# A change to a kernel

A Trainium2 kernel in raw Bass. Each change is traced through the code before it is run; then its result is given, and at the end why.

## The inputs

The reference program's inputs, by name, type and shape:

~~~text
x: float32 [3125, 128]
src: int32 [100000]
dst: int32 [100000]
L0_gnn_kernel: float32 [128, 128]
L0_gnn_kernel_attention: float32 [256, 1]
L1_gnn_Wm1: float32 [256, 256]
L1_gnn_bm1: float32 [256]
L1_gnn_Wm2: float32 [256, 256]
L1_gnn_bm2: float32 [256]
L1_gnn_Wm3: float32 [256, 128]
L1_gnn_bm3: float32 [128]
L1_gnn_Wn1: float32 [256, 256]
L1_gnn_bn1: float32 [256]
L1_gnn_Wn2: float32 [256, 128]
L1_gnn_bn2: float32 [128]
~~~

## The kernel

This version passes the check below. Parts that the changes do not touch are left out, as marked.

~~~python
import concourse.bass as bass
from concourse import mybir
from contextlib import ExitStack
P = 128
N = 3125
D = 128
H = 256
E = 100000
NBLK, BLK = 25, 125
TILES = 784
QROWS, QTILES = 112, 7
ACT_TILES = 4
REAL_ROWS = E // (QTILES * P)
REST = E - REAL_ROWS * QTILES * P
PAD_DST = N
LOAD_ROWS = ((0, 96), (96, REAL_ROWS))
ROW_PARTS = ((0, 112), (112, BLK))
WIN = 25
SBLK, SW = 5, 625
WM = WIN * SBLK
ROWS_A = 16
NWIN = N // WIN
WPB = BLK // WIN
GATHERED = 2
HEAD = GATHERED + 1
TPT = 2
RING = 4
KEYS = TILES + 6
HEADS = 3
STAGES = 3
ROWS_AT = HEADS + 1
PACK = 1024
PR = 4
BPT = 4
TURNS_A = (NBLK - 1) // BPT
BANK_BLKS = 3
CH = -(-NBLK // BANK_BLKS)
CUT_CH = 5
PROB_CUT = CUT_CH * BANK_BLKS * BLK
BANKS_AT = (0, 0, 0, 0, 1, 1, 1, 2, 2, 2)
PROB_CUTS = ((0, PROB_CUT), (PROB_CUT, N))
WEIGH_AT = (2, 4)
LEAKY_AT = (3, 4)
SHIFT_AT = 2
EXP_AT = 0
LOW_AT = 1
CAP_AT = 4
GT = 4
GE = GT * P
GROUPS = TILES // GT
GW = 42
GWM = 3 * GW
GUN = 4
NPAD = N + 1 + GW
STEPS = (N + GW) // GW + 1
EPS_ALPHA = 1e-07
EPS_LN = 1e-05
SLOPE = 0.2
CLIP = 2.0
fp32 = mybir.dt.float32
f32r = mybir.dt.float32r
bf16 = mybir.dt.bfloat16
i32 = mybir.dt.int32
i16 = mybir.dt.int16
ALU = mybir.AluOpType
ACT = mybir.ActivationFunctionType
AX = mybir.AxisListType
def bounded(value, low, high):
    return value.with_bounds(min_val=low, max_val=high)
class Counted:
    def __init__(self, ctx, nc, name):
        self.sem = ctx.enter_context(nc.semaphore(name))
        self.n = 0
    def inc(self, instruction, by=1):
        instruction.then_inc(self.sem, by)
        self.n += by
        return self.n
def index_tables(nc, src, dst, x, w0, att, T, scr_tile, scr_dst, scr_win, scr_pass, scr_eye, table_b):
    with ExitStack() as ctx:
        def sb(name, shape, dt):
            return ctx.enter_context(nc.sbuf_tensor(name, shape, dt))
        EL = QTILES * P
# ... lines 83 to 115 left out
        KB = 3
        psK = [ctx.enter_context(nc.psum_tensor(f"psK{i}", [P, 512], fp32)) for i in range(KB)]
        psT = [ctx.enter_context(nc.psum_tensor(f"psT{i}", [P, 512], fp32)) for i in range(4)]
        keys_read = ctx.enter_context(nc.semaphore("keys_read"))
        w_in = ctx.enter_context(nc.semaphore("w_in"))
        x_in = ctx.enter_context(nc.semaphore("x_in"))
        k_turned = ctx.enter_context(nc.semaphore("k_turned"))
        k_copied = ctx.enter_context(nc.semaphore("k_copied"))
        ka_done = ctx.enter_context(nc.semaphore("ka_done"))
        wk_ready = ctx.enter_context(nc.semaphore("wk_ready"))
        a1b_ready = ctx.enter_context(nc.semaphore("a1b_ready"))
        x_turned = ctx.enter_context(nc.semaphore("x_turned"))
        x_copied = ctx.enter_context(nc.semaphore("x_copied"))
        h_done = ctx.enter_context(nc.semaphore("h_done"))
        h_copied = ctx.enter_context(nc.semaphore("h_copied"))
        s1_done = ctx.enter_context(nc.semaphore("s1_done"))
        s1_copied = ctx.enter_context(nc.semaphore("s1_copied"))
        iota_done = ctx.enter_context(nc.semaphore("iota_done"))
        dst_edges_in = ctx.enter_context(nc.semaphore("dst_edges_in"))
        src_edges_in = ctx.enter_context(nc.semaphore("src_edges_in"))
        padded = ctx.enter_context(nc.semaphore("padded"))
        keys_ready = ctx.enter_context(nc.semaphore("keys_ready"))
        keys_turned = ctx.enter_context(nc.semaphore("keys_turned"))
        tile_range = ctx.enter_context(nc.semaphore("tile_range"))
        range_out = ctx.enter_context(nc.semaphore("range_out"))
        range_back = ctx.enter_context(nc.semaphore("range_back"))
        dst16_ready = ctx.enter_context(nc.semaphore("dst16_ready"))
        dst16_out = ctx.enter_context(nc.semaphore("dst16_out"))
        windows_ready = ctx.enter_context(nc.semaphore("windows_ready"))
        groups_ready = ctx.enter_context(nc.semaphore("groups_ready"))
        windows_out = ctx.enter_context(nc.semaphore("windows_out"))
        tables_out = ctx.enter_context(nc.semaphore("tables_out"))
        tables_back = ctx.enter_context(nc.semaphore("tables_back"))
        passes_done = ctx.enter_context(nc.semaphore("passes_done"))
        step_done = Counted(ctx, nc, "step_done")
        eye_ready = ctx.enter_context(nc.semaphore("eye_ready"))
        eye_out = ctx.enter_context(nc.semaphore("eye_out"))
        zpad_ready = ctx.enter_context(nc.semaphore("zpad_ready"))
        zpad_out = ctx.enter_context(nc.semaphore("zpad_out"))
# ... lines 155 to 178 left out
        def _(sp):
# ... lines 180 to 200 left out
            for a, z in ROW_PARTS:
                sp.dma_start(scr_eye.rearrange("(k p) n -> p k n", p=BLK)[a:z, :, :], eye[a:z, :, :]).then_inc(eye_out, 16)
            sp.wait_ge(dst16_ready, 1)
            sp.dma_start(scr_dst.rearrange("(q n) -> q n", n=EL), dst16[:, :]).then_inc(dst16_out, 16)
# ... lines 205 to 222 left out
        def _(dve):
            def step(ins):
                dve.wait_ge(step_done.sem, step_done.inc(ins))
# ... lines 226 to 269 left out
            dve.wait_ge(wk_ready, 2)
            dve.tensor_scalar(a1b[:, :], onesf[:, :], wk[:, D:D + 1], None, ALU.mult).then_inc(a1b_ready, 1)
            dve.wait_ge(keys_read, ACT_TILES)
            step(dve.tensor_copy(T.row_keys[:, 0, :], T.edge_keys[:, 0, :]))
# ... lines 274 to 316 left out
        def _(act):
# ... lines 318 to 326 left out
            for k in range(ACT_TILES):
                act.wait_ge(keys_turned, k + 1)
                act.activation(T.edge_keys[:, :, 0:TILES].rearrange("p c (q k) -> p c q k", k=QTILES)[:, :, :, k],
                               psK[k % KB][:, 0:4 * QROWS].rearrange("p (c q) -> p c q", c=4), ACT.Copy).then_inc(keys_read, 1)
            for b in range(NBLK):
# ... lines 332 to 340 left out
def attention(nc, T, scr_eye, wm1, bm1, table_a, table_b):
    with ExitStack() as ctx:
        def sb(name, shape, dt):
            return ctx.enter_context(nc.sbuf_tensor(name, shape, dt))
        def sem(name):
            return ctx.enter_context(nc.semaphore(name))
        W2 = D + 1
        SWE, WME = SW + 1, WM + 1
        HALF = SWE // 2
        xn = T.x1
        hx, s1r = T.hx, T.s1r
        cnt = sb("cnt", [P, 2, N], fp32)
        pr = sb("pr", [BLK, PR, N], fp32)
        acc = sb("acc", [BLK, NBLK, W2], fp32)
        head_m = sb("head_m", [P, HEADS, WME, HEAD], bf16)
        head_n = sb("head_n", [P, HEADS, GATHERED, SWE], bf16)
        third_n = sb("third_n", [P, HEADS, SWE], bf16)
        ring_m = sb("ring_m", [P, RING, WME, TPT], bf16)
        ring_n = sb("ring_n", [P, RING, TPT, SWE], bf16)
        block_keys = sb("block_keys", [P, 2, 2 * KEYS], i16)
        row_at = sb("row_at", [P, ROWS_AT, GATHERED], i32)
        caps = sb("caps", [BLK, 2], fp32)
        stage = sb("stage", [P, STAGES, SWE], fp32)
        psC = [ctx.enter_context(nc.psum_tensor(f"psC{i}", [P, 2, 512], fp32)) for i in range(2)]
        psO = [ctx.enter_context(nc.psum_tensor(f"psO{i}", [P, 512], fp32)) for i in range(2)]
        psX = ctx.enter_context(nc.psum_tensor("psX", [P, 512], fp32))
        psD = ctx.enter_context(nc.psum_tensor("psD", [P, 512], fp32))
        banks = [psO[0], psO[1], psX, psD]
        NB = 3
        PAIRS = -(-NBLK // 2)
        DM = 4
        DCUTS = -(-WIN // DM)
        ones = sb("ones_t", [WIN, P], fp32)
        mask = sb("mask", [P, WIN], fp32)
        node_has = sb("node_has", [WIN, NWIN], fp32)
        node_inv = sb("node_inv", [WIN, NWIN], fp32)
        spread = pr[0:WIN, 2, :].rearrange("p (m w) -> p m w", m=WIN)
        a_st = pr[:, 3, 0:NB * 2 * H].rearrange("p (s b h) -> p s b h", s=NB, b=2)
        rest = pr[:, 3, NB * 2 * H:2 * NB * 2 * H].rearrange("p (s b h) -> p s b h", s=NB, b=2)
        b_st = cnt[0:BLK, 1, 0:NB * 3 * H].bitcast(bf16).rearrange("p (s b c h) -> p s b c h", s=NB, b=2, c=3)
        w = cnt[:, 1, NB * 3 * H:NB * 3 * H + 2 * H]
        b1 = cnt[:, 1, NB * 3 * H + 2 * H:NB * 3 * H + 3 * H]
        cleared = sem("cleared")
        caps_ready = sem("caps_ready")
        head_ready = sem("head_ready")
        head_free = sem("head_free")
        row_ready = sem("row_ready")
        third_ready = sem("third_ready")
        gathered = [[sem(f"row_in{i}_{k}") for k in range(GATHERED)] for i in range(HEADS)]
        ring_ready = [sem(f"ring_ready{i}") for i in range(TPT)]
        keys_shifted = sem("keys_shifted")
        ring_free = sem("ring_free")
        window_summed = sem("window_summed")
        bank_read = sem("bank_read")
        stage_out = [sem(f"stage_out{i}") for i in range(STAGES)]
        sp_order = sem("sp_order_a")
        pool_order = sem("pool_order_a")
        low_ready = sem("low_ready")
        capped_ready = sem("capped_ready")
        leaky_ready = sem("leaky_ready")
# ... lines 401 to 423 left out
        def chunk(c):
            return list(range(c * BANK_BLKS, min(NBLK, (c + 1) * BANK_BLKS)))
        def pair(g):
            return list(range(2 * g, min(NBLK, 2 * g + 2)))
        def pairs_of(c):
            return [g for g in range(PAIRS) if 0 <= c < CH and pair(g)[-1] // BANK_BLKS == c]
        def some_nodes(c):
            return c * DM, min(WIN, (c + 1) * DM)
        def chunks_at(v, u):
            in_pair = (v % 2) * WPB + u
            start = sum(BANKS_AT[:in_pair])
            return range(start, start + BANKS_AT[in_pair]) if v >= 0 else ()
        def blocks(eng, body):
            for v in range(-1, TURNS_A * BPT):
                body(0, v)
        def window_loads(eng, tag):
            regs = [eng.alloc_register(f"{tag}_win{i}") for i in range(WPB)]
            def load(t, v, a, z):
                eng.reg_load(regs[a % WPB:a % WPB + z - a], T.win_tab[0:1, bass.ds(t * (BPT * WPB) + (v + 1) * WPB + a, z - a)])
            def tiles(u):
                packed = eng.snap(regs[u], min_val=1, max_val=PACK * TILES)
                first = eng.snap(packed >> 10, min_val=0, max_val=TILES - 1)
                end = eng.snap(packed & (PACK - 1), min_val=1, max_val=TILES)
                return first, end
            return load, tiles
# ... lines 449 to 453 left out
            def body(t, v):
                for u in range(WPB):
                    first, end = tiles(u)
                    head(t, v, u, first)
                    with eng.Fori(first + HEAD, end, TPT) as n:
                        n = bounded(n, HEAD, TILES - 1 + HEAD)
                        now = eng.snap(turn, min_val=1, max_val=10**6)
                        tile(n, now, now & (RING - 1), t, v, u)
                        eng.reg_add(turn, turn, 1)
                    after(t, v, u)
                    if u == 1:
                        load(t, v, 2, 4)
                    if u == 3:
                        load(t, v, 4, 5)
                        load(t, v, 5, 7)
            return body
        @block.sync
        def _(sp):
            for s in range(STAGES):
                sp.sem_inc(stage_out[s], 32)
            def body(t, v):
                for u in range(WPB):
                    w = (v + 1) * WPB + u
                    if u == 0:
                        sp.wait_ge(prob_ready, (t * BPT + v + 2) * 2)
                        sp.sem_inc(sp_order, 1)
                    sp.wait_ge(bank_read, t * (BPT * WPB) + w + 3)
                    sp.sem_inc(sp_order, 1)
                    sp.dma_start(cnt[u * WIN:u * WIN + ROWS_A, (v + 1) % 2, :], stage[0:ROWS_A * SBLK, w % STAGES, 0:SW]).then_inc(stage_out[w % STAGES], 16)
                    sp.dma_start(cnt[u * WIN + ROWS_A:(u + 1) * WIN, (v + 1) % 2, :], stage[ROWS_A * SBLK:WM, w % STAGES, 0:SW]).then_inc(stage_out[w % STAGES], 16)
# ... lines 484 to 502 left out
        def _(pool):
            def clear():
                pool.memset(pr[:, 0, :], 0.0).then_inc(cleared, 1)
                pool.memset(hx[:, 0, :], 0.0).then_inc(cleared, 1)
                pool.memset(acc[:, :, :], 0.0).then_inc(cleared, 1)
                pool.wait_ge(cleared, 3)
                pool.sem_inc(prob_ready, 4)
            def pick():
                pool.memset(ones[:, :], 1.0).then_inc(mask_ready, 1)
                pool.memset(mask[:, :], 1.0).then_inc(mask_ready, 1)
                pool.wait_ge(mask_ready, 2)
                pool.affine_select(out=mask[:, :], in_=mask[:, :], compare_op=ALU.is_ge, fill=0.0, base=0,
                                   pattern=[[-SBLK, WIN]], channel_multiplier=1).then_inc(mask_ready, 1)
                pool.wait_ge(mask_ready, 3)
                pool.affine_select(out=mask[:, :], in_=mask[:, :], compare_op=ALU.is_ge, fill=0.0, base=SBLK - 1,
                                   pattern=[[SBLK, WIN]], channel_multiplier=-1).then_inc(mask_ready, 1)
            regs = [pool.alloc_register(f"pool_win{i}") for i in range(WPB)]
            def rows_of(w, u):
                first = pool.snap(pool.snap(regs[u % WPB], min_val=0, max_val=PACK * TILES) >> 10, min_val=0, max_val=TILES - 1)
                pool.tensor_copy(row_at[:, w % ROWS_AT, :], T.edge_keys[:, 1, bass.ds(first, GATHERED)]).then_inc(row_ready, 1)
            pool.reg_load(regs[0:1], T.win_tab[0:1, 0:1])
            rows_of(0, 0)
            def body(t, v):
                made = t * (BPT * WPB) + (v + 1) * WPB + 1
                pool.reg_load(regs[1:WPB], T.win_tab[0:1, bass.ds(made, WPB - 1)])
                pool.reg_load(regs[0:1], T.win_tab[0:1, bass.ds(made + WPB - 1, 1)])
                for u in range(WPB):
                    w = (v + 1) * WPB + u
                    pool.wait_ge(row_ready, t * (BPT * WPB) + w + 1)
                    pool.wait_ge(head_free, t * (BPT * WPB) + w + 1)
                    pool.sem_inc(pool_order, 1)
                    for s in range(GATHERED):
                        pool.indirect_dma_start(head_n[:, w % HEADS, s, :], None, scr_eye,
                                                bass.IndirectOffsetOnAxis(ap=row_at[:, w % ROWS_AT, s:s + 1], axis=0)).then_inc(gathered[w % HEADS][s], 16)
                    rows_of(w + 1, u + 1)
                    if v == -1 and u == 1:
                        clear()
                    if v == 0 and u == 0:
                        pick()
            blocks(pool, body)
            pool.wait_ge(chunk_done, CH + TURNS_A * 2 * CH)
            pool.wait_ge(spread_ready, 4)
            pool.tensor_tensor(spread, node_inv[:, :].rearrange("p (o w) -> p o w", o=1).broadcast_to([WIN, WIN, NWIN]),
                               T.ident[0:WIN, 0:WIN].rearrange("p (m o) -> p m o", o=1).broadcast_to([WIN, WIN, NWIN]), ALU.mult).then_inc(spread_ready, 1)
            for g in range(PAIRS):
                s, i = g % NB, len(pair(g))
                pool.wait_ge(part_ready[1], g + 1)
                pool.tensor_tensor(rest[:, s, 0:i, :], rest[:, s, 0:i, :], b_st[:, s, 0:i, 1, :], ALU.subtract).then_inc(rest_ready[1], 1)
        @block.tensor
        def _(pe):
            pe.sem_inc(head_free, HEADS)
            pe.sem_inc(window_summed, HEADS)
            pe.sem_inc(ring_free, RING)
            pe.sem_inc(chunk_done, CH)
            def sum_chunk(t, v, c):
                n = (v // 2) * CH + c
                if c in (0, CUT_CH):
                    pe.wait_ge(prob_ready, (t * BPT + 2 * (v // 2)) * 2 + (5 if c == 0 else 6))
                pe.wait_ge(chunk_added, t * (2 * CH) + n + (1 if t == 0 else 1 + len(banks) - 2))
                bank = banks[n % len(banks)] if t == 0 else psO[n % 2]
                first = (v // 2) * 2
                for a, b in enumerate(chunk(c)):
                    for k in range(2):
                        last = pe.matmul(bank[0:BLK, a * W2:(a + 1) * W2], pr[:, (first + k) % PR, b * BLK:(b + 1) * BLK],
                                         hx[:, bass.ds(t * BPT + first + k, 1), 0:W2].rearrange("p o w -> p (o w)"), start=(k == 0), stop=(k == 1))
                last.then_inc(chunk_done, 1)
            def head(t, v, u, first):
                w = (v + 1) * WPB + u
                bank = psC[w % 2]
                for c in chunks_at(v, u):
                    sum_chunk(t, v, c)
                pe.wait_ge(bank_read, t * (BPT * WPB) + w + 1)
                pe.wait_ge(head_ready, t * (BPT * WPB) + w + 1)
                for s in range(GATHERED):
                    pe.wait_ge(gathered[w % HEADS][s], 16 * (w // HEADS) + 16)
                    for k in range(2):
                        last = pe.matmul(bank[0:WME, k, 0:HALF], head_m[:, w % HEADS, :, s], head_n[:, w % HEADS, s, k * HALF:(k + 1) * HALF],
                                         start=(s == 0), stop=True, skip_group_check=True)
                last.then_inc(head_free, 1)
            def tile(n, now, slot, t, v, u):
                bank = psC[((v + 1) * WPB + u) % 2]
                for s in range(TPT):
                    pe.wait_ge(ring_ready[s], now)
                    for k in range(2):
                        last = pe.matmul(bank[0:WME, k, 0:HALF], ring_m[:, bass.ds(slot, 1), :, s].rearrange("p o m -> p (o m)"),
                                         ring_n[:, bass.ds(slot, 1), s, k * HALF:(k + 1) * HALF].rearrange("p o n -> p (o n)"),
                                         start=False, stop=True, skip_group_check=True)
                last.then_inc(ring_free, 1)
            def after(t, v, u):
                w = (v + 1) * WPB + u
                pe.wait_ge(third_ready, t * (BPT * WPB) + w + 1)
                for k in range(2):
                    last = pe.matmul(psC[w % 2][0:WME, k, 0:HALF], head_m[:, w % HEADS, :, GATHERED], third_n[:, w % HEADS, k * HALF:(k + 1) * HALF],
                                     start=False, stop=True, skip_group_check=True)
                last.then_inc(window_summed, 1)
            blocks(pe, windows(pe, "pe", head, tile, after))
            pe.wait_ge(mask_ready, 4)
            pe.wait_ge(bank_read, NWIN + 2)
            pe.wait_ge(chunk_added, 2 * TURNS_A * CH + len(banks))
            pe.matmul(psD[0:WIN, 0:NWIN], mask[0:WM, :], T.edges_of[0:WM, :], start=True, stop=True).then_inc(nodes_summed, 1)
            for c in range(2):
                sum_chunk(TURNS_A, 0, c)
            pe.wait_ge(loaded, 32)
# ... lines 606 to 632 left out
        def _(act):
            act.sem_inc(bank_read, 2)
            def exp(b):
                slot = pr[:, (b + 1) % PR, :]
                act.wait_ge(capped_ready, b + 1)
                act.activation(slot, slot, ACT.Exp, bias=caps[:, 1:2], scale=-1.0).then_inc(exp_ready, 1)
            def body(t, v):
                slot = pr[:, (v + 2) % PR, :]
                b = t * BPT + v + 1
                for u in range(WPB):
                    w = (v + 1) * WPB + u
                    act.wait_ge(window_summed, t * (BPT * WPB) + w + 1 + HEADS)
                    act.wait_ge(stage_out[w % STAGES], 32 * (w // STAGES) + 32)
                    act.activation(stage[0:WME, w % STAGES, :].rearrange("p (k n) -> p k n", k=2), psC[w % 2][0:WME, :, 0:HALF], ACT.Copy,
                                   accum_out=T.edges_of[0:WME, bass.ds(t * (BPT * WPB) + w, 1)]).then_inc(bank_read, 1)
                    if u == EXP_AT and v >= 0:
                        exp(v)
                    if u == LOW_AT:
                        if v >= 0:
                            act.wait_ge(chunk_done, t * (2 * CH) + (v // 2) * CH + CH)
                        else:
                            act.wait_ge(caps_ready, 2)
                        act.activation(slot, s1r[0:BLK, :], ACT.Relu, bias=T.s2_low[:, bass.ds(b, 1)], scale=SLOPE).then_inc(low_ready, 1)
                    if u == CAP_AT:
                        act.wait_ge(leaky_ready, (t * BPT + v + 2) * 2)
                        act.activation(slot, slot, ACT.Relu, bias=caps[:, 0:1], scale=-1.0).then_inc(capped_ready, 1)
            blocks(act, body)
# ... lines 660 to 689 left out
        def _(dve):
            def step(ins):
                dve.wait_ge(chain.sem, chain.inc(ins))
            dve.memset(caps[:, 0:1], 2.0 * CLIP).then_inc(caps_ready, 1)
            dve.memset(caps[:, 1:2], CLIP).then_inc(caps_ready, 1)
            dve.sem_inc(chunk_added, len(banks))
            dve.tensor_copy(block_keys[:, 0, :], T.row_keys[:, :, :].rearrange("p c n -> p (c n)")).then_inc(keys_shifted, 1)
            def add_chunk(t, v, c):
                n = (v // 2) * CH + c
                blks = chunk(c)
                dve.wait_ge(chunk_done, t * (2 * CH) + n + 1 + CH)
                part = acc[:, blks[0]:blks[-1] + 1, :]
                bank = banks[n % len(banks)] if t == 0 else psO[n % 2]
                dve.tensor_tensor(part, bank[0:BLK, 0:len(blks) * W2].rearrange("p (b w) -> p b w", w=W2),
                                  part, ALU.add).then_inc(chunk_added, 1)
            def leaky(t, v, part):
                cols = slice(*PROB_CUTS[part])
                slot = pr[:, (v + 2) % PR, cols]
                if part == 0:
                    dve.wait_ge(low_ready, t * BPT + v + 2)
                dve.scalar_tensor_tensor(slot, s1r[0:BLK, cols], T.s2_up[:, bass.ds(t * BPT + v + 1, 1)], slot, ALU.add, ALU.max).then_inc(leaky_ready, 1)
            def weigh(t, v, part):
                slot = pr[:, (v + 1) % PR, slice(*PROB_CUTS[part])]
                if part == 0:
                    for s in range(STAGES):
                        stored = ((t * BPT + v + 1) * WPB - 1 - s) // STAGES + 1
                        dve.wait_ge(stage_out[s], 32 * stored + 32)
                    dve.wait_ge(exp_ready, t * BPT + v + 1)
                dve.tensor_tensor(slot, slot, cnt[0:BLK, v % 2, slice(*PROB_CUTS[part])], ALU.mult).then_inc(prob_ready, 1)
            def shift_keys(v):
                dve.tensor_scalar(block_keys[:, (v + 2) % 2, :], block_keys[:, (v + 1) % 2, :], -float(WM * WPB), None, ALU.add).then_inc(keys_shifted, 1)
            def hot_rows(at, n, v, u, tiles):
                keys = block_keys[:, (v + 1) % 2, bass.ds(n + (n & 1) * (KEYS - 1), tiles)].rearrange("p (o s) -> p o s", o=1)
                iota = T.iota_m if tiles == TPT else T.iota_h
                return dve.tensor_tensor(at, iota[:, u, :, :], keys.broadcast_to([P, WME, tiles]), ALU.is_equal)
            def head(t, v, u, first):
                w = (v + 1) * WPB + u
                if u == 0:
                    dve.wait_ge(keys_shifted, t * BPT + v + 2)
                dve.wait_ge(window_summed, t * (BPT * WPB) + w + 1)
                hot_rows(head_m[:, w % HEADS, :, :], first, v, u, HEAD).then_inc(head_ready, 1)
                dve.tensor_scalar(third_n[:, w % HEADS, :], T.iota_n[:, :],
                                  T.edge_keys[:, 1, bass.ds(first + GATHERED, 1)], None, ALU.is_equal).then_inc(third_ready, 1)
            def tile(n, now, slot, t, v, u):
                dve.wait_ge(ring_free, now)
                hot_rows(ring_m[:, bass.ds(slot, 1), :, :].rearrange("p o m s -> p (o m) s"), n, v, u, TPT)
                for s in range(TPT):
                    dve.tensor_scalar(ring_n[:, bass.ds(slot, 1), s, :].rearrange("p o n -> p (o n)"), T.iota_n[:, :],
                                      T.edge_keys[:, 1, bass.ds(n + s, 1)], None, ALU.is_equal).then_inc(ring_ready[s], 1)
            def after(t, v, u):
                if v >= 0 and u in WEIGH_AT:
                    weigh(t, v, WEIGH_AT.index(u))
                if u in LEAKY_AT:
                    leaky(t, v, LEAKY_AT.index(u))
                if u == SHIFT_AT:
                    shift_keys(v)
                summed = (v, u - 1) if u else (v - 1, WPB - 1)
                for c in chunks_at(*summed):
                    add_chunk(t, summed[0], c)
# ... lines 749 to 751 left out
            dve.wait_ge(nodes_summed, 1)
            dve.tensor_scalar(node_has[:, :], psD[0:WIN, 0:NWIN], 1.0, None, ALU.min).then_inc(spread_ready, 1)
            dve.tensor_scalar(node_inv[:, :], psD[0:WIN, 0:NWIN], 1.0, None, ALU.max).then_inc(spread_ready, 1)
            dve.wait_ge(spread_ready, 2)
            dve.reciprocal(node_inv[:, :], node_inv[:, :]).then_inc(spread_ready, 1)
# ... lines 757 to 760 left out
            def sums(c):
# ... lines 762 to 764 left out
                den = T.den[:, blks[0]:blks[-1] + 1]
                step(dve.tensor_scalar(den, acc[:, blks[0]:blks[-1] + 1, D], EPS_ALPHA, None, ALU.add))
                step(dve.reciprocal(den, den))
                for b in blks:
# ... lines 769 to 775 left out
                step(last)
                dve.tensor_scalar(den, T.mv[:, blks[0]:blks[-1] + 1, 1], EPS_LN, None, ALU.add).then_inc(var_ready, 1)
            def normalise(c):
                blks = chunk(c)
                dve.wait_ge(std_ready, c + 1)
                den = T.den[:, blks[0]:blks[-1] + 1]
                step(dve.reciprocal(den, T.std[:, blks[0]:blks[-1] + 1]))
                for b in blks:
                    last = dve.tensor_scalar(xn[:, b, :], xn[:, b, :], T.mv[:, b, 0:1], T.den[:, b:b + 1], ALU.subtract, ALU.mult)
                last.then_inc(rows_ready, 1)
            def tables(g):
                s, i = g % NB, len(pair(g))
                dve.wait_ge(ab_done, g + 1)
                if g >= NB:
                    dve.wait_ge(a_out[s], 32 * (g // NB))
                dve.tensor_tensor(a_st[:, s, 0:i, :], psC[g % 2][0:BLK, 0, 0:i * H].rearrange("p (b h) -> p b h", h=H),
                                  b1[0:BLK, :].rearrange("p (o h) -> p o h", o=1).broadcast_to([BLK, i, H]), ALU.add).then_inc(a_ready, 1)
                dve.wait_ge(part_ready[0], g + 1)
                if g >= NB:
                    dve.wait_ge(part_ready[2], g - NB + 1)
                dve.tensor_tensor(rest[:, s, 0:i, :], psC[g % 2][0:BLK, 1, 0:i * H].rearrange("p (b h) -> p b h", h=H), b_st[:, s, 0:i, 0, :], ALU.subtract).then_inc(rest_ready[0], 1)
# ... lines 797 to 803 left out
class Update:
    CB = 4
    def __init__(self, nc, ctx, T, out, ps1, ps2, psA):
        def sb(name, shape, dt):
            return ctx.enter_context(nc.sbuf_tensor(name, shape, dt))
        def sem(name):
            return ctx.enter_context(nc.semaphore(name))
        self.T, self.out = T, out
        self.cuts = [(a * BLK, min(NBLK, a + self.CB) * BLK) for a in range(0, NBLK, self.CB)]
        CW = self.CB * BLK
# ... lines 814 to 833 left out
    def sync(self, sp):
        T = self.T
        rows = self.out.rearrange("(b n) f -> n b f", b=NBLK)
        for c, (a, z) in enumerate(self.cuts):
            sp.wait_ge(self.rows_ready, c + 1)
            for p0, p1 in ROW_PARTS:
                sp.dma_start(rows[p0:p1, a // BLK:z // BLK, :], T.x1[p0:p1, a // BLK:z // BLK, :]).then_inc(self.out_done, 16)
        sp.wait_ge(self.out_done, 32 * len(self.cuts))
    def tensor(self, pe):
        T, cuts, psM, psU, psV, msg, u1 = self.T, self.cuts, self.psM, self.psU, self.psV, self.msg, self.u1
        CUTS = len(cuts)
# ... lines 845 to 872 left out
    def scalar(self, act):
        T, cuts = self.T, self.cuts
        CUTS = len(cuts)
# ... lines 876 to 888 left out
    def vector(self, dve):
        T, cuts, psM, psV = self.T, self.cuts, self.psM, self.psV
        CUTS = len(cuts)
        def step(ins):
            dve.wait_ge(self.chain.sem, self.chain.inc(ins))
        for c in range(CUTS + 4):
            if c < CUTS:
# ... lines 896 to 899 left out
                if c >= 2:
                    dve.wait_ge(self.msg_ready, c - 1)
                dve.tensor_scalar(self.has[:, c % 2, 0:z - a], T.inv[:, a:z], 0.0, None, ALU.is_gt).then_inc(self.has_ready, 1)
                bs = slice(a // BLK, z // BLK)
                dve.scalar_tensor_tensor(T.x1[:, bs, :], T.x1[:, bs, :], 2.0,
# ... lines 905 to 922 left out
            if 3 <= c <= CUTS + 2:
# ... lines 924 to 935 left out
                step(last)
                dve.tensor_scalar(T.den[:, bs], T.mv[:, bs, 1], EPS_LN, None, ALU.add).then_inc(self.var_ready, 1)
def messages(nc, T, wm2, bm2, table_a, table_b, scr_dst, bm3, wm3, bn1, wn1, wn2, bn2, out):
    with ExitStack() as ctx:
        def sb(name, shape, dt):
            return ctx.enter_context(nc.sbuf_tensor(name, shape, dt))
        def sem(name):
            return ctx.enter_context(nc.semaphore(name))
        BR = 65
# ... lines 945 to 963 left out
        ps1 = [[ctx.enter_context(nc.psum_tensor(f"ps1_{i}{k}", [P, GE], fp32)) for k in range(2)] for i in range(2)]
        ps2 = [ctx.enter_context(nc.psum_tensor(f"ps2_{i}", [P, 2, H], fp32)) for i in range(2)]
        psA = [ctx.enter_context(nc.psum_tensor(f"psA_{i}", [P, 512], fp32)) for i in range(2)]
# ... lines 967 to 972 left out
        pool_order = sem("pool_order")
# ... lines 974 to 993 left out
        update = Update(nc, ctx, T, out, ps1, ps2, psA)
        block = ctx.enter_context(nc.Block())
        LAST = GROUPS - GUN
        def sweeps(eng, start, body, end):
            passes = eng.value_load(T.passes_i[0:1, 0:1], min_val=1, max_val=STEPS)
            with eng.Fori(0, passes) as p:
                n0 = eng.snap(p * GROUPS, min_val=0, max_val=STEPS * GROUPS)
                if start:
                    start(n0)
                body(n0, 0, True, False)
                with eng.Fori(GUN, LAST, GUN) as i:
                    i = bounded(i, GUN, LAST - GUN)
                    body(eng.snap(p * GROUPS + i, min_val=0, max_val=STEPS * GROUPS), i, False, False)
                body(eng.snap(p * GROUPS + LAST, min_val=0, max_val=STEPS * GROUPS), LAST, False, True)
                end(p)
        @block.sync
        def _(sp):
# ... lines 1011 to 1020 left out
            regs = [sp.alloc_register(f"sp_base{u}") for u in range(GUN)]
            def body(n, i, first, last):
                sp.reg_load(regs, T.base_i[0:1, bass.ds(i, GUN)])
                for u in range(GUN):
                    base = sp.snap(regs[u], min_val=0, max_val=N + 1)
                    sp.wait_ge(h1_summed, (n + u) * 2 + 2)
                    sp.sem_inc(sp_order, 1)
                    sp.dma_start(bw[0:GWM, u, :], table_b.rearrange("n (c h) -> (n c) h", c=3)[bass.ds(base * 3, GWM), :]).then_inc(window_in[u], 16)
                    sp.dma_start(dstb[0:GWM, u, :], scr_dst.rearrange("(o e) -> o e", o=1)[:, bass.ds((i + u) * GE, GE)].broadcast_to([GWM, GE])).then_inc(dst_in[u], 16)
            def end(p):
                sp.wait_ge(tables_next, p + 1)
                sp.sem_inc(sp_order, 1)
# ... lines 1033 to 1035 left out
        def _(pool):
            pool.iota(third_i[:, :], [[0, 1]], base=0, channel_multiplier=1).then_inc(setup_done, 1)
            def release(n, u, k):
                if k == 0:
                    pool.wait_ge(idx_ready, n + u + 1)
                elif k == 1:
                    pool.wait_ge(h1_summed, (n + u) * 2 + 3)
                elif k == 2:
                    pool.wait_ge(agg_summed, n + u - 2)
                else:
                    pool.wait_ge(h2_summed, (n + u) * 2 - 1)
            def body(n, i, first, last):
                for u in range(GUN):
                    for k in range(GT):
                        if k == 0 or not first:
                            release(n, u, k)
                            pool.sem_inc(pool_order, 1)
                        pool.indirect_dma_start(ga[:, u, k, :], None, table_a,
                                                bass.IndirectOffsetOnAxis(ap=idx[:, u, k:k + 1], axis=0)).then_inc(gathered[u][k], 16)
            def end(p):
                pool.wait_ge(tables_next, p + 1)
                pool.sem_inc(pool_order, 1)
            sweeps(pool, None, body, end)
        @block.tensor
        def _(pe):
# ... lines 1061 to 1098 left out
            def aggregate(n, u):
                pe.wait_ge(part3_ready, (n + u) * 2 + 2)
                pe.wait_ge(agg_added, n + u + 1)
                bank = psG[u % 2]
                for t in range(GT):
                    for c in range(3):
                        for k in range(2):
                            last = pe.matmul(bank[:, k, :], h2[c][:, u % 2, t, k * P:(k + 1) * P], hot_e[:, u % GUN, t, :],
                                             start=(t == 0 and c == 0 and k == 0), stop=True, skip_group_check=True)
                last.then_inc(agg_summed, 1)
            def body(n, i, first, last):
                for u in range(GUN):
                    hidden2(n, u)
                    if not (last and u == GUN - 1):
                        hidden1(n, u + 1)
                    if not (first and u == 0):
                        aggregate(n, u - 1)
                if last:
                    aggregate(n, GUN - 1)
            def end(p):
                pe.wait_ge(tables_next, p + 1)
# ... lines 1120 to 1123 left out
        def _(act):
            act.sem_inc(h2_summed, 4)
            act.sem_inc(agg_summed, 2)
            def indices(i, u):
                act.activation(idx[:, u, :], T.edge_keys[:, 2, bass.ds((i + u) * GT, GT)], ACT.Copy).then_inc(idx_ready, 1)
            def high(n, u):
                act.wait_ge(h2_summed, (n + u) * 2 + 2)
                for k in range(2):
                    act.wait_ge(h1_summed, (n + u) * 2 + 2 * GUN + 1 + k)
                    act.activation(h1_hi[:, u % 2, k, :], ps1[u % 2][k][:, :], ACT.Relu).then_inc(hi_ready, 1)
            def part1(n, u, q):
                act.wait_ge(h2_summed, (n + u) * 2 + q + 5)
                act.activation(h2[0][:, u % 2, 2 * q:2 * q + 2, :], ps2[q][:, :, :], ACT.Relu).then_inc(part1_ready, 1)
            def part2(n, u, q):
                act.wait_ge(rest_ready, (n + u) * 2 + q + 3)
                act.activation(h2[1][:, u % 2, 2 * q:2 * q + 2, :], rest1[:, u % 2, 2 * q:2 * q + 2, :], ACT.Copy).then_inc(part2_ready, 1)
            def start(n):
                for u in range(GUN):
                    act.activation(idx[:, u, :], T.edge_keys[:, 2, u * GT:(u + 1) * GT], ACT.Copy).then_inc(idx_ready, 1)
                high(n, 0)
            agg_flat = T.agg[:, :, :].rearrange("p k n -> p (k n)")
            act.activation(agg_flat, T.ident[:, 0:1].broadcast_to([P, 2 * NPAD]), ACT.Copy, scale=0.0).then_inc(agg_cleared, 1)
            def body(n, i, first, last):
                for u in range(GUN):
                    act.wait_ge(agg_summed, n + u + 1)
                    part1(n, u, 0)
                    if not last:
                        indices(i + GUN, u)
                    part1(n, u, 1)
                    if not (last and u == GUN - 1):
                        high(n, u + 1)
                    part2(n, u, 0)
                    part2(n, u, 1)
            def end(p):
                act.wait_ge(tables_next, p + 1)
# ... lines 1159 to 1161 left out
        def _(dve):
            def step(ins):
                dve.wait_ge(chain.sem, chain.inc(ins))
# ... lines 1165 to 1168 left out
            dve.tensor_copy(w_hi[:, :, :], w[:, :, :]).then_inc(split_done, 1)
            dve.tensor_scalar(third[:, :], third_i[:, :], 21846.0, None, ALU.mult).then_inc(setup_done, 1)
            dve.wait_ge(split_done, 1)
            dve.tensor_tensor(w_lo[:, :, :], w[:, :, :], w_hi[:, :, :].bitcast(fp32), ALU.subtract).then_inc(split_done, 1)
# ... lines 1173 to 1190 left out
            def one_hots(n, i, u):
                s = u % GUN
                dve.wait_ge(dst_in[s], (n if u < GUN else n + GUN) * 4 + 16)
                dve.tensor_scalar(hot_t[0:GWM, s, :], dstb[0:GWM, s, :], T.neg_base[0:GWM, bass.ds(i + u, 1)],
                                  third[0:GWM, 0:1], ALU.add, ALU.is_equal)
                dve.tensor_tensor(hot_e[:, s, :, :], T.iota_n[:, 0:GW].rearrange("p (o w) -> p o w", o=1).broadcast_to([P, GT, GW]),
                                  T.edge_keys[:, 3, bass.ds((i + u) * GT, GT)].rearrange("p (t o) -> p t o", o=1).broadcast_to([P, GT, GW]),
                                  ALU.is_equal).then_inc(hot_ready, 1)
            def low(n, u):
                for k in range(2):
                    dve.wait_ge(hi_ready, (n + u) * 2 + 1 + k)
                    dve.scalar_tensor_tensor(h1_lo[:, u % 2, k, :], ps1[u % 2][k][:, :], 0.0, h1_hi[:, u % 2, k, :].bitcast(fp32),
                                             ALU.max, ALU.subtract).then_inc(lo_ready, 1)
            def rest(n, u, q):
                dve.wait_ge(part1_ready, (n + u) * 2 + q + 1)
                dve.scalar_tensor_tensor(rest1[:, u % 2, 2 * q:2 * q + 2, :], ps2[q][:, :, :], 0.0, h2[0][:, u % 2, 2 * q:2 * q + 2, :],
                                         ALU.max, ALU.subtract).then_inc(rest_ready, 1)
            def part3(n, u, q):
                dve.wait_ge(part2_ready, (n + u) * 2 + q + 1)
                dve.tensor_tensor(h2[2][:, u % 2, 2 * q:2 * q + 2, :], rest1[:, u % 2, 2 * q:2 * q + 2, :], h2[1][:, u % 2, 2 * q:2 * q + 2, :],
                                  ALU.subtract).then_inc(part3_ready, 1)
            def start(n):
                one_hots(n, 0, 0)
                one_hots(n, 0, 1)
                low(n, 0)
            def body(n, i, first, last):
                if not first:
                    dve.reg_mov(before, regs[GUN - 1])
                dve.reg_load(regs, T.base_i[0:1, bass.ds(i, GUN)])
                def sums_at(u):
                    reg = before if u < 0 else regs[u]
                    return T.agg[:, :, bass.ds(dve.snap(reg, min_val=0, max_val=N + 1), GW)]
                def add_sums(u, at):
                    dve.wait_ge(agg_summed, n + u + 3)
                    dve.wait_ge(agg_added, n + u + 2)
                    dve.tensor_tensor(at, psG[u % 2][:, :, :], at, ALU.add).then_inc(agg_added, 1)
                for u in range(GUN):
                    at = sums_at(u - 1) if not (first and u == 0) else None
                    if at is not None:
                        dve.lower_ap(at)
                    rest(n, u, 0)
                    rest(n, u, 1)
                    if not (last and u == GUN - 1):
                        low(n, u + 1)
                    part3(n, u, 0)
                    part3(n, u, 1)
                    if not (last and u >= GUN - 2):
                        one_hots(n, i, u + 2)
                    if at is not None:
                        add_sums(u - 1, at)
                if last:
                    add_sums(GUN - 1, sums_at(GUN - 1))
            def end(p):
                dve.wait_ge(agg_added, (p + 1) * GROUPS + 2)
                dve.tensor_scalar(T.edge_keys[:, 3, 0:TILES], T.edge_keys[:, 3, 0:TILES], -float(GW), None, ALU.add).then_inc(sweep_done, 1)
                dve.tensor_scalar(T.neg_base[:, :], T.neg_base[:, :], -float(GW), None, ALU.add).then_inc(sweep_done, 1)
                dve.tensor_scalar(T.base_row[:, :], T.base_row[:, :], float(GW), float(N + 1), ALU.add, ALU.min).then_inc(sweep_done, 1)
                dve.wait_ge(sweep_done, p * 4 + 3)
                dve.tensor_copy(T.base_i[:, :], T.base_row[:, :]).then_inc(sweep_done, 1)
                dve.wait_ge(sweep_done, p * 4 + 4)
                dve.sem_inc(tables_next, 1)
# ... lines 1252 to 1257 left out
def gnn_kernel(nc, x, src, dst, w0, att, wm1, bm1, wm2, bm2, wm3, bm3, wn1, bn1, wn2, bn2, out):
    def dram(name, shape, dt):
        return nc.dram_tensor(name, shape, dt, kind="Internal").ap()
# ... lines 1261 to 1264 left out
    scr_eye = dram("scr_eye", (SW, SW + 1), bf16)
    table_a = dram("table_a", (N, H), fp32)
    table_b = dram("table_b", (NPAD, 3 * H), bf16)
    with ExitStack() as ctx:
        def sb(name, shape, dt):
            return ctx.enter_context(nc.sbuf_tensor(name, shape, dt))
        T = Tables()
        T.edge_keys = sb("edge_keys", [P, 4, KEYS], fp32)
        T.iota_n = sb("iota_n", [P, SW + 1], i16)
        T.win_tab = sb("win_tab", [1, NWIN + WPB], i32)
        T.base_row = sb("base_row", [1, GROUPS], fp32)
        T.base_i = sb("base_i", [1, GROUPS], i32)
        T.neg_base = sb("neg_base", [P, GROUPS], fp32)
        T.passes_f = sb("passes_f", [1, 1], fp32)
        T.passes_i = sb("passes_i", [1, 1], i32)
        T.edges_of = sb("edges_of", [P, NWIN], fp32)
        T.ident = sb("ident", [P, P], fp32)
        T.x1 = sb("x1", [BLK, NBLK, D], fp32)
        T.den = sb("den", [BLK, NBLK], fp32)
        T.std = sb("std", [BLK, NBLK], fp32)
        T.stats = sb("stats", [BLK, NBLK, 6], fp32)
        T.mv = sb("mv", [BLK, NBLK, 2], fp32)
        T.x1T = sb("x1T", [D, N], fp32)
        T.hx_inv = sb("hx_inv", [P, N + 2 * (D + 2)], fp32)
        T.inv = T.hx_inv[:, 0:N]
        with ExitStack() as early:
            def sb_early(name, shape, dt):
                return early.enter_context(nc.sbuf_tensor(name, shape, dt))
# ... lines 1293 to 1301 left out
        T.agg = sb("agg", [P, 2, NPAD], fp32)
        T.w3 = sb("w3_u", [P, 2, D], fp32)
        T.b3 = sb("b3_u", [D, 1], fp32)
        T.wa = sb("wa_u", [P, 2, H], fp32)
        T.ba = sb("ba_u", [P, 2], fp32)
        T.wb = sb("wb_u", [P, 2, D], fp32)
        T.bb = sb("bb_u", [P, D], fp32)
        messages(nc, T, wm2, bm2, table_a, table_b, scr_dst, bm3, wm3, bn1, wn1, wn2, bn2, out)
_INS = ["x", "src", "dst", "L0_gnn_kernel", "L0_gnn_kernel_attention", "L1_gnn_Wm1", "L1_gnn_bm1", "L1_gnn_Wm2",
        "L1_gnn_bm2", "L1_gnn_Wm3", "L1_gnn_bm3", "L1_gnn_Wn1", "L1_gnn_bn1", "L1_gnn_Wn2", "L1_gnn_bn2"]
def kernel(**inputs):
# ... lines 1313 to 1318 left out
    for name in _INS:
        a = np.ascontiguousarray(inputs[name])
        arrays[f"in_{name}"] = a
        args.append(nc.dram_tensor(f"in_{name}", a.shape, mb.dt.from_np(a.dtype), kind="ExternalInput").ap())
    out = nc.dram_tensor("out_0", (N, D), mb.dt.float32, kind="ExternalOutput").ap()
# ... lines 1324 to 1326 left out
~~~

## The check

Each version is built for the chip and then run in the instruction-level simulator with its race detector on. The run must end, and the outputs must be finite and agree with the reference within bounds. A version can fail by a data race, a semaphore race, a deadlock, NaN or inf, wrong values, a read of memory that it has not written, or a refusal by the build. The simulator fills memory that was never written with NaN and refuses most reads of bytes that still belong to an earlier tile.

## Change 1, to the kernel above

~~~diff
--- before.py
+++ after.py
@@ -358,7 +358,7 @@
         ring_m = sb("ring_m", [P, RING, WME, TPT], bf16)
         ring_n = sb("ring_n", [P, RING, TPT, SWE], bf16)
         block_keys = sb("block_keys", [P, 2, 2 * KEYS], i16)
-        row_at = sb("row_at", [P, ROWS_AT, GATHERED], i32)
+        row_at = sb("row_at", [P, ROWS_AT, HEAD], i32)
         caps = sb("caps", [BLK, 2], fp32)
         stage = sb("stage", [P, STAGES, SWE], fp32)
         psC = [ctx.enter_context(nc.psum_tensor(f"psC{i}", [P, 2, 512], fp32)) for i in range(2)]
@@ -385,7 +385,7 @@
         head_ready = sem("head_ready")
         head_free = sem("head_free")
         row_ready = sem("row_ready")
-        third_ready = sem("third_ready")
+        third_in = [sem(f"third_in{i}") for i in range(HEADS)]
         gathered = [[sem(f"row_in{i}_{k}") for k in range(GATHERED)] for i in range(HEADS)]
         ring_ready = [sem(f"ring_ready{i}") for i in range(TPT)]
         keys_shifted = sem("keys_shifted")
@@ -519,7 +519,7 @@
             regs = [pool.alloc_register(f"pool_win{i}") for i in range(WPB)]
             def rows_of(w, u):
                 first = pool.snap(pool.snap(regs[u % WPB], min_val=0, max_val=PACK * TILES) >> 10, min_val=0, max_val=TILES - 1)
-                pool.tensor_copy(row_at[:, w % ROWS_AT, :], T.edge_keys[:, 1, bass.ds(first, GATHERED)]).then_inc(row_ready, 1)
+                pool.tensor_copy(row_at[:, w % ROWS_AT, :], T.edge_keys[:, 1, bass.ds(first, HEAD)]).then_inc(row_ready, 1)
             pool.reg_load(regs[0:1], T.win_tab[0:1, 0:1])
             rows_of(0, 0)
             def body(t, v):
@@ -535,6 +535,10 @@
                         pool.indirect_dma_start(head_n[:, w % HEADS, s, :], None, scr_eye,
                                                 bass.IndirectOffsetOnAxis(ap=row_at[:, w % ROWS_AT, s:s + 1], axis=0)).then_inc(gathered[w % HEADS][s], 16)
                     rows_of(w + 1, u + 1)
+                    pool.wait_ge(window_summed, w + 1)
+                    pool.sem_inc(pool_order, 1)
+                    pool.indirect_dma_start(third_n[:, w % HEADS, :], None, scr_eye,
+                                            bass.IndirectOffsetOnAxis(ap=row_at[:, w % ROWS_AT, GATHERED:HEAD], axis=0)).then_inc(third_in[w % HEADS], 16)
                     if v == -1 and u == 1:
                         clear()
                     if v == 0 and u == 0:
@@ -590,7 +594,7 @@
                 last.then_inc(ring_free, 1)
             def after(t, v, u):
                 w = (v + 1) * WPB + u
-                pe.wait_ge(third_ready, t * (BPT * WPB) + w + 1)
+                pe.wait_ge(third_in[w % HEADS], 16 * (w // HEADS) + 16)
                 for k in range(2):
                     last = pe.matmul(psC[w % 2][0:WME, k, 0:HALF], head_m[:, w % HEADS, :, GATHERED], third_n[:, w % HEADS, k * HALF:(k + 1) * HALF],
                                      start=False, stop=True, skip_group_check=True)
@@ -728,8 +732,6 @@
                     dve.wait_ge(keys_shifted, t * BPT + v + 2)
                 dve.wait_ge(window_summed, t * (BPT * WPB) + w + 1)
                 hot_rows(head_m[:, w % HEADS, :, :], first, v, u, HEAD).then_inc(head_ready, 1)
-                dve.tensor_scalar(third_n[:, w % HEADS, :], T.iota_n[:, :],
-                                  T.edge_keys[:, 1, bass.ds(first + GATHERED, 1)], None, ALU.is_equal).then_inc(third_ready, 1)
             def tile(n, now, slot, t, v, u):
                 dve.wait_ge(ring_free, now)
                 hot_rows(ring_m[:, bass.ds(slot, 1), :, :].rearrange("p o m s -> p (o m) s"), n, v, u, TPT)
~~~

### Trace

1. The diff, hunk by hunk.
- `row_at` grows from `[P, 4, 2]` to `[P, 4, 3]` i32, so 32 to 48 bytes per partition.
- Semaphore `third_ready` goes; `third_in[0..2]` comes.
- `rows_of` copies three key columns, `bass.ds(first, HEAD)`, into `row_at[:, w % ROWS_AT, :]`.
- Pool's body gains, after `rows_of(w + 1, u + 1)`, a wait on `window_summed`, a `sem_inc(pool_order, 1)` and an indirect DMA into `third_n[:, w % HEADS, :]`, indexed by `row_at[:, w % ROWS_AT, GATHERED:HEAD]`.
- PE `after` waits on `third_in[w % HEADS]` instead of `third_ready`.
- DVE `head` no longer writes `third_n`.

2. Space and shapes. The growth is 16 bytes per partition, so no sum is called for. The destination row is SWE = 626 bf16, and `scr_eye` is `(SW, SW + 1)` = (625, 626) bf16, so one gathered row fits the slot. The DMA is issued from Pool and indirect, the route that the Trainium skill's DMA page assigns to indirect copies; it casts nothing and touches no PSUM. It is the same form as the two gathers beside it.

3. Index bounds. `first` is at most 783, so the copy reads at most column 785 of KEYS = 790. The removed DVE instruction read column `first + GATHERED` as well, so that column was in use under the same name. Could a key there exceed 624 and send the gather out of bounds? Padding values are set in left-out lines. By average density, 784 tiles over 125 windows is about 6.3 tiles each, so the last window starts near tile 777 and its third tile is near 779. Real edges end in tile 781. `is_equal` against `iota_n` in the old code and the gather of the same key give the same one-hot if the key is in range, as it must be for the first two tiles. The printed lines show no fault.

4. The new semaphore count. Window w uses `third_in[w % 3]` and PE waits `16 * (w // 3) + 16`. w=0: 16. w=3: 32 on semaphore 0. w=124: semaphore 1, 16*41+16 = 672; windows 1, 4, ..., 124 are 42 DMAs, giving 672. Can DMAs of w and w+3 be in flight together, so that partial increments mix? The second is issued after `pool.wait_ge(window_summed, w + 1)` with its own w, that is w+4. PE starts the semaphore with `sem_inc(window_summed, HEADS)` = 3, so w+4 means windows 0..w are finished, and window w finished only after its wait on `third_in`. Closed.

5. Reuse of `third_n`. Window 3 writes slot 0; Pool waits for `window_summed` >= 4, which is window 0's last matmul done. PE's read in `after` is thereby finished. For w=124 the wait is 125, so windows 0..121 are done, and slot 1 was last read by window 121. Closed. The writer before the first read is the DMA, and PE waits for all 16 increments.

6. What went with the removed DVE write. `head_m[:, w % HEADS, :, GATHERED]` is still written by `hot_rows(...)` with `head_ready`, which PE awaits in `head` before `after`. No other printed wait uses `third_ready`. The left-out lines of `windows` show nothing here.

7. Deadlock. Pool at w waits for window w-3 to finish. That window's head gathers and third gather were issued in iteration w-3, earlier in Pool's order. `clear()` comes after w=1, whose wait is for 2, already met by 3; `pick()` comes after w=5, whose wait needs window 2. PE needs `prob_ready` from `clear` only in `sum_chunk` with v >= 0, at w >= 5. SP needs it at w=0, and Pool reaches `clear` without it: w=0 and w=1 wait `head_free` for 1 and 2 against an initial 3. No cycle appears.

8. Reads of `row_at` against its rewriting. The slots are w % 4. Iteration w calls `rows_of(w + 1, ...)`, which writes slot (w+1) % 4, last holding window w-3. Before the change the readers of that slot were the two head gathers of w-3. The protecting wait is `pool.wait_ge(head_free, ... w + 1)`: with 3 initial increments it means heads 0..w-3 finished, and each PE head waits on `gathered` of its window. That covers the two old readers exactly.

9. Does it cover the third reader? At w=3, Pool waits `row_ready` >= 4 and `head_free` >= 4, so head 0 is finished. It issues the gathers of window 3 and then `rows_of(4, 4)`, writing `row_at[:, 0, :]`, all three columns. The third DMA of window 0 reads `row_at[:, 0, 2:3]`. Its completion is awaited only in PE's `after(0)`, which comes after head 0 and its loop of tiles. `head_free` from head 0 therefore says nothing about it.

10. Could an earlier `window_summed` wait cover it? Iteration 2 waits for 3, the initial value, so no window is known finished. Iteration 3's wait for 4 would prove window 0 finished, but it stands after `rows_of(4, 4)`. In a middle trip, w=60: `rows_of(61)` rewrites slot 1, used by window 57. The known facts are heads 0..57 finished and, from iteration 59's wait for 60, windows 0..56 finished. Window 57's third DMA is uncovered. At w=124 the write to slot 1 meets window 121's DMA, with windows only up to 120 known. The gap is one window throughout.

11. Could queue order cover it? The DMA is issued before the copy on Pool, but issue is not completion. The skill's DMA page says a later descriptor's completion shows that earlier ones on that engine's queue have finished reading. The only completions known are of the gathers of w-3, issued before the third DMA of w-3. `row_ready` counts only the copies. No printed edge orders the offset read before the copy. One reservation: if the offsets are taken wholly while Pool generates descriptors, the read ends early. The Trainium skill does not say when the offsets are read. The ring of HEADS + 1 slots, guarded through gather completion, treats them as read until the DMA completes.

12. Weighing. Counts, `third_n` reuse, bounds and progress close. The remaining fault is the write-after-read on `row_at`: the copy of `rows_of(w + 1)` against the third gather of window w-3, unordered first at w=3 and at every later window. The forecast is a data race, with doubt only over how the offset read of an indirect DMA is placed.

Verdict before the run: it fails with a data race (chance of passing: 30 in 100).

### Result

The version failed with a data race.

~~~text
RaceCondition: Single-core race (core 0)
WRITE(row_at) without proper synchronization with prior op READ(row_at) that updates third_in0 to 16, but this WRITE only waited on third_in0 >= 0.
Prior Instruction I-1183 :  PL DMACopy out=[dt.bfloat16@third_n_set:[[1878, 128], [1, 626]]] in=[dt.bfloat16@scr_eye_set:[[626, 625], [1, 626]], dt.int32@row_at_set+2:[[12, 128], [1, 1]], R[Pool_last_index_1181]] queue=qPoolDynamic mode=Copy oob_is_err=True cce_op=AluOpType.bypass single_packet=False ant_dge_precooked=False  update:S[third_in0]+=16
Current Instruction I-1250 :  PL TensorCopy out=[dt.int32@row_at_set:[[12, 128], [1, 3]]] in=[dt.float32@edge_keys_set:R[Pool_tmp_1257][[3160, 128], [1, 3]]]  update:S[row_ready]++1
~~~

## Trying a fix

Steps 9 and 10 found it: I-1183 is window 0's third gather, reading `row_at_set+2`, and I-1250 is `rows_of(4, 4)`, with only `third_in0 >= 0` awaited. The repair must put `window_summed` >= w + 1 ahead of that copy; the wait already exists, so moving it needs no space.

~~~diff
--- before.py
+++ after.py
@@ -535,7 +535,7 @@
                         pool.indirect_dma_start(head_n[:, w % HEADS, s, :], None, scr_eye,
                                                 bass.IndirectOffsetOnAxis(ap=row_at[:, w % ROWS_AT, s:s + 1], axis=0)).then_inc(gathered[w % HEADS][s], 16)
-                    rows_of(w + 1, u + 1)
                     pool.wait_ge(window_summed, w + 1)
                     pool.sem_inc(pool_order, 1)
+                    rows_of(w + 1, u + 1)
                     pool.indirect_dma_start(third_n[:, w % HEADS, :], None, scr_eye,
                                             bass.IndirectOffsetOnAxis(ap=row_at[:, w % ROWS_AT, GATHERED:HEAD], axis=0)).then_inc(third_in[w % HEADS], 16)
~~~

With three initial increments, `window_summed` >= w + 1 proves windows 0 to w-3 finished, each after PE's wait for its third gather. The slot reused by `rows_of(w + 1, u + 1)` is that of window w-3, so the gap of one window closes. The same iteration already held this wait, and window w-3 needs nothing Pool has yet to issue, so no deadlock appears. The remaining risk is a hidden fault, such as a third key outside `scr_eye`. Chance of passing: 86 in 100.

The patched version passed the check.

The pass confirms the order that the moved wait supplies; the patched version was not run on a chip. It cures the fault and keeps the third gather. It gives up the freedom to copy window w+1's keys before window w-3 is finished. "The repair must put `window_summed` >= w + 1 ahead of that copy" is too strict: with a fifth slot through `ROWS_AT`, the previous iteration's wait for w covers the reused slot.

## Why change 1 failed

The rule that decides the case shows in the message: the checker counts the offset operand of an indirect DMA as still being read until what the overwriting instruction has waited for proves that read over, and here that takes a wait that proves the DMA complete.

Before the change each slot of `row_at` had two readers, the head gathers. PE's `head` awaits both before it increments `head_free`, so Pool's `head_free` wait protected the copy. Harm on a chip is not shown by the run.

The trace in hindsight. The forecast of the change was right. Steps 8 to 10 decided it.

Step 11 is false in "The only completions known are of the gathers of w-3": iteration w-1's wait for w also proves the third gathers of windows 0 to w-4, as step 10 had found. Those too precede the third gather of w-3, so the finding stands.

Step 3 rested on left-out padding lines and an average; the patched version's pass shows no key out of range on the check's inputs. Step 11's doubt about the offset read is settled for the checker, which holds it open to completion, and not for a chip.

To carry over. When an indirect DMA is added that reads its offsets from an existing ring, recount the ring's depth against the wait that proves this DMA complete, placed before the rewrite, and not against the wait that covers the ring's earlier readers.
